# A change to a kernel

A Trainium2 kernel in Tile for eight cores. Each change is traced through the code before it is run; then its result is given, and at the end why.

## The inputs

From the reference program:

~~~python
kernel_name = 'mk_sandwich_d1_jaxref_r8_185eba'
~~~

The reference program's inputs, by name, type and shape, before any split over the cores:

~~~text
L0_attn_x: bfloat16 [8, 512, 128]
L0_attn_ln1_w: bfloat16 [128]
L0_attn_Wq: bfloat16 [128, 128]
L0_attn_Wk: bfloat16 [128, 128]
L0_attn_Wv: bfloat16 [128, 128]
L0_attn_rel_bias: bfloat16 [32, 16]
L0_attn_scale: bfloat16 [16]
L0_attn_Wo: bfloat16 [128, 128]
L0_attn_ln2_w: bfloat16 [128]
L0_attn_W1: bfloat16 [128, 512]
L0_attn_W2: bfloat16 [512, 128]
L0_ffn_router_w: bfloat16 [8, 128]
L0_ffn_gate_w: bfloat16 [8, 352, 128]
L0_ffn_up_w: bfloat16 [8, 352, 128]
L0_ffn_down_w: bfloat16 [8, 128, 352]
~~~

## The kernel

This version passes the check below.

~~~python
import math
from contextlib import ExitStack
import ml_dtypes
import numpy as np
from concourse import bass, mybir
from concourse.libnrt import (
    PhysicalAddress,
    get_dma_mask_from_physical,
    logical_to_physical_core_id,
)
BF = mybir.dt.bfloat16
F32 = mybir.dt.float32
AF = mybir.ActivationFunctionType
ALU = mybir.AluOpType
AX = mybir.AxisListType
ET = mybir.EngineType
CORES = ("core_a", "core_b", "hbm")
NSYNC = mybir.DependencyInfo(mybir.DependencyClass.NoSync, mybir.DependencyReason.DATA)
def input_shard_spec():
    return {
        "L0_attn_x": (CORES, None, None),
        "L0_ffn_gate_w": (CORES, None, None),
        "L0_ffn_up_w": (CORES, None, None),
        "L0_ffn_down_w": (CORES, None, None),
    }
def _bucket(d):
    if d < 16:
        return d
    return min(16 + int(np.float32(np.log(np.float32(d) / np.float32(16))) / np.float32(math.log(8.0)) * np.float32(16)), 31)
C_ID, C_BLK, C_SEL0, C_MASK = 0, 128, 256, 384
C_END = 388
def _consts():
    a = np.zeros((128, C_END), np.float32)
    p = np.arange(128)
    a[p, C_ID + p] = 1.0
    a[:, C_BLK:C_BLK + 128] = (p[:, None] // 8 == p[None, :] // 8)
    for c in range(4):
        a[:, C_MASK + c] = (p // 8) % 4 == c
    a[:, C_SEL0] = 1.0
    b = np.zeros((32, 256), np.float32)
    for i in range(256):
        b[_bucket(i + 1), i] += 1.0
        b[31, i] -= 1.0
    return [v.astype(ml_dtypes.bfloat16) for v in (a, b)]
def kernel(tc, ins, outs):
    nc = tc.nc
    x = ins["L0_attn_x"]
    out = outs[0]
    ca, cb = _consts()
    ca_d = nc.inline_tensor(ca, name="ca_d")
    cb_d = nc.inline_tensor(cb, name="cb_d")
    def raw(i):
        return i.ins if hasattr(i, "ins") else i
    def dep(frm, to):
        tc.add_manual_dep(raw(frm), raw(to).name, NSYNC, reason="order")
    es = ExitStack()
    with es:
        cp = es.enter_context(tc.sbuf_pool(name="cp", bufs=1))
        wk = es.enter_context(tc.sbuf_pool(name="wk", bufs=2))
        pp = es.enter_context(tc.sbuf_pool(name="pp", bufs=8))
        dr = es.enter_context(tc.tile_pool(name="dr", bufs=1, space=bass.MemoryType.DRAM))
        es2 = ExitStack()
        ps_m = es2.enter_context(tc.psum_pool(name="ps_m", bufs=3))
        ps_s = es2.enter_context(tc.psum_pool(name="ps_s", bufs=2))
        ps_y = es2.enter_context(tc.psum_pool(name="ps_y", bufs=1))
        misc = [ps_m]
        def mtile(shape, dt=F32):
            return misc[0].tile(shape, dt, name="mm", tag="m")
        mine = cp.tile([128, 1152], BF, name="mine")
        every = cp.tile([128, 8, 1152], BF, name="every")
        gb = [cp.tile([128, 8, 256], BF, name=f"gb{h}") for h in range(2)]
        tcc = es.enter_context(tc.collective(replica_groups=[list(range(8))], shared_outs=[every[:], gb[0][:], gb[1][:]], sems=3))
        nc.scalar.preload_act_table_set("natural_log_exp_and_others")
        xs = cp.tile([128, 4, 128], BF, name="xs")
        nc.sync.dma_start(out=xs[:].rearrange("p (h t) d -> p h (t d)", h=2), in_=x[0, :, :].rearrange("(h p t) d -> p h (t d)", h=2, t=2))
        sc32 = cp.tile([32, 16], BF, name="sc32")
        nc.scalar.dma_start(out=sc32[:], in_=ins["L0_attn_scale"][:].partition_broadcast(32))
        relb = cp.tile([32, 16], BF, name="relb")
        nc.scalar.dma_start(out=relb[:], in_=ins["L0_attn_rel_bias"][:, :])
        cst = cp.tile([128, C_END], BF, name="cst")
        nc.sync.dma_start(out=cst[:], in_=ca_d[:, :])
        oh = cp.tile([32, 256], BF, name="oh")
        nc.sync.dma_start(out=oh[:], in_=cb_d[:, :])
        wqkv = cp.tile([128, 3, 128], BF, name="wqkv")
        ln1 = cp.tile([128, 1], BF, name="ln1")
        sch = cp.tile([128, 1], BF, name="sch")
        nc.gpsimd.dma_start(out=ln1[:], in_=ins["L0_attn_ln1_w"][:].unsqueeze(1))
        nc.gpsimd.dma_start(out=wqkv[:, 0, :], in_=ins["L0_attn_Wq"][:, :])
        nc.gpsimd.dma_start(out=wqkv[:, 1, :], in_=ins["L0_attn_Wk"][:, :])
        nc.gpsimd.dma_start(out=sch[:], in_=ins["L0_attn_scale"][:].unsqueeze(1).broadcast_to([16, 8]))
        nc.gpsimd.dma_start(out=wqkv[:, 2, :], in_=ins["L0_attn_Wv"][:, :])
        ga = cp.tile([128, 3, 128], BF, name="ga")
        ua = cp.tile([128, 3, 128], BF, name="ua")
        da = cp.tile([128, 352], BF, name="da")
        wo = cp.tile([128, 128], BF, name="wo")
        w1 = cp.tile([128, 512], BF, name="w1")
        w2 = cp.tile([128, 4, 128], BF, name="w2")
        ln2 = cp.tile([128, 1], BF, name="ln2")
        rw = cp.tile([8, 128], BF, name="rw")
        fm = cp.tile([128, 8], F32, name="fm")
        eps6 = cp.tile([128, 1], F32, name="eps6")
        halfm = cp.tile([128, 2], F32, name="halfm")
        vx = cp.tile([128, 4, 16, 9], BF, name="vx")
        fsb = cp.tile([16, 384], BF, name="fsb")
        fdr = dr.tile([16, 384], BF, name="fdr")
        ee = cp.tile([128, 16, 256], BF, name="ee")
        qm = cp.tile([128, 2, 4, 256], BF, name="qm")
        rbs = cp.tile([32, 16], F32, name="rbs")
        rbh = cp.tile([32, 2, 16], BF, name="rbh")
        st = cp.tile([128, 4, 6], F32, name="st")
        mv = cp.tile([128, 4, 2], F32, name="mv")
        vv = cp.tile([128, 2, 4], F32, name="vv")
        rab = cp.tile([128, 2, 4], F32, name="rab")
        xn = cp.tile([128, 4, 128], BF, name="xn")
        xl = cp.tile([128, 4, 128], F32, name="xl")
        xlb = cp.tile([128, 4, 128], BF, name="xlb")
        xnT = cp.tile([128, 512], BF, name="xnT")
        xr = cp.tile([128, 512], BF, name="xr")
        qn = cp.tile([128, 512], BF, name="qn")
        kn = cp.tile([128, 512], BF, name="kn")
        ktm = cp.tile([128, 4, 512], BF, name="ktm")
        ident = cst[:, C_ID:C_ID + 128]
        blk1 = cst[:, C_BLK:C_BLK + 128]
        perm = lambda a: a.rearrange("b (j c) -> b c j", c=4)
        fap = fdr[:]
        def rev(kb, n):
            a = xnT[:]
            return bass.AP(a.tensor, a.offset + kb * 128 + 127, [list(a.ap[0]), [128, n], [-1, 128]])
        def bns(hf):
            for t in range(2):
                nc.vector.bn_stats(out=st[:, hf * 2 + t, :], in_=xs[:, hf * 2 + t, :])
        def stats(hf):
            bns(hf)
            stats2(hf)
        def stats2(hf):
            for t in range(2):
                nc.vector.bn_aggr(out=mv[:, hf * 2 + t, :], in_=st[:, hf * 2 + t, :])
            h2 = slice(hf * 2, hf * 2 + 2)
            nc.vector.tensor_scalar(out=vv[:, 0, h2], in0=mv[:, h2, 1], scalar1=1.0 + 1e-6, scalar2=1e-11, op0=ALU.mult, op1=ALU.add)
            nc.vector.tensor_scalar(out=vv[:, 1, h2], in0=mv[:, h2, 1], scalar1=1e-5, scalar2=None, op0=ALU.add)
            nc.scalar.activation(out=vv[:, :, h2], in_=vv[:, :, h2], func=AF.Ln)
            nc.scalar.activation(out=rab[:, :, h2], in_=vv[:, :, h2], func=AF.Exp, scale=-0.5)
        def normx(hf):
            for t in range(2):
                b = hf * 2 + t
                nc.vector.tensor_scalar(out=xn[:, b, :], in0=xs[:, b, :], scalar1=mv[:, b, 0:1], scalar2=rab[:, 0, b:b + 1], op0=ALU.subtract, op1=ALU.mult)
            xnp = mtile([128, 2, 128], BF)
            for t in range(2):
                nc.tensor.transpose(out=xnp[:, t, :], in_=xn[:, hf * 2 + t, :], identity=ident)
            return xnp
        def evacx(hf, xnp):
            hs = slice(hf * 256, hf * 256 + 256)
            nc.vector.tensor_scalar(out=xnT[:, hs].rearrange("p (q t) -> p t q", t=2), in0=xnp[:], scalar1=fm[:, 4:5], scalar2=None, op0=ALU.mult)
        def proj(hf):
            hs = slice(hf * 256, hf * 256 + 256)
            qk = mtile([128, 512])
            nc.tensor.matmul(out=qk[:, 0:256], lhsT=wqkv[:, 0, :], rhs=xnT[:, hs], start=True, stop=True)
            nc.tensor.matmul(out=qk[:, 256:512], lhsT=wqkv[:, 1, :], rhs=rev(hf * 2, 2), start=True, stop=True)
            sq = wk.tile([128, 512], BF, name="sq")
            nc.scalar.activation(out=sq[:], in_=qk[:], func=AF.Square)
            sm_ = ps_y.tile([128, 512], F32, name="qs", tag="yp")
            nc.tensor.matmul(out=sm_[:], lhsT=blk1, rhs=sq[:], start=True, stop=True)
            rr = wk.tile([128, 512], F32, name="rr")
            nc.scalar.activation(out=rr[:], in_=sm_[:], func=AF.Ln, bias=eps6[:])
            nc.scalar.activation(out=rr[:], in_=rr[:], func=AF.Exp, scale=-0.5)
            return qk, rr
        def qkn(hf, qk, rr, part=0):
            hs = slice(hf * 256, hf * 256 + 256)
            def ktmask(c):
                nc.vector.tensor_scalar(out=ktm[:, c, hs], in0=kn[:, hs], scalar1=fm[:, c:c + 1], scalar2=None, op0=ALU.mult)
            def knorm():
                nc.vector.tensor_tensor(out=kn[:, hs], in0=qk[:, 256:512], in1=rr[:, 256:512], op=ALU.mult)
            def qnorm():
                nc.vector.scalar_tensor_tensor(out=qn[:, hs], in0=qk[:, 0:256], scalar=fm[:, 6:7], in1=rr[:, 0:256], op0=ALU.mult, op1=ALU.mult)
                for j in range(4):
                    p4 = slice(32 * j, 32 * j + 32)
                    if hf == 0 and j >= 2:
                        nc.scalar.activation(out=qm[p4, hf, j, :], in_=qn[p4, hs], func=AF.Copy)
                    else:
                        nc.vector.tensor_copy(out=qm[p4, hf, j, :], in_=qn[p4, hs])
            if hf == 0:
                qnorm()
                knorm()
                for c in range(4):
                    ktmask(c)
            else:
                qnorm()
                yield
                knorm()
                yield
                for c in range(4):
                    ktmask(c)
                    if c % 2:
                        yield
            yield
        def vproj(hf):
            hs = slice(hf * 256, hf * 256 + 256)
            nc.vector.tensor_copy(out=xr[:, hs].rearrange("p (n k) -> p n k", n=2), in_=rev(hf * 2, 2))
            v_ps = mtile([128, 2, 128])
            for t in range(2):
                nc.tensor.matmul(out=v_ps[:, t, :], lhsT=xr[:, (hf * 2 + t) * 128:(hf * 2 + t + 1) * 128], rhs=wqkv[:, 2, :], start=True, stop=True)
            return v_ps
        def vevac(hf, v_ps):
            nc.vector.tensor_copy(out=vx[:, hf * 2:hf * 2 + 2, :, 0:8], in_=v_ps[:].rearrange("p k (h d) -> p k h d", h=16))
        ms_ = es.enter_context(tc.manual_schedule(engines={ET.DVE, ET.PE, ET.Activation}))
        if True:
            nc.vector.memset(eps6[:], 1e-6)
            nc.vector.memset(halfm[:], -0.5)
            nc.vector.memset(vx[:], 1.0)
            nc.vector.memset(fsb[:, 0:128], 0.0)
            nc.vector.memset(qm[:], 0.0)
            stats(0)
            nc.vector.tensor_tensor(out=rbs[:].rearrange("b (c j) -> b c j", c=4), in0=perm(relb[:]), in1=perm(sc32[:]), op=ALU.mult)
            nc.vector.tensor_copy(out=rbh[:, 0, :], in_=rbs[:])
            nc.vector.tensor_tensor(out=rbh[:, 1, :], in0=rbs[:], in1=rbh[:, 0, :], op=ALU.subtract)
            fps = mtile([16, 256])
            for i in range(2):
                nc.tensor.matmul(out=fps[:], lhsT=rbh[:, i, :], rhs=oh[:], start=i == 0, stop=i == 1)
            nc.scalar.activation(out=fsb[:, 128:384], in_=fps[:], func=AF.Exp)
            nc.sync.dma_start(out=fdr[:], in_=fsb[:])
            for c in range(4):
                src = bass.AP(fap.tensor, fap.offset + c * 4 * 384, [[1, 128], [384, 4], [1, 256]])
                nc.sync.dma_start(out=ee[:, c * 4:c * 4 + 4, :], in_=src)
            xnp0 = normx(0)
            nc.vector.tensor_copy(out=fm[:, 4:5], in_=ln1[:])
            bns(1)
            evacx(0, xnp0)
            stats2(1)
            qk0, rr0 = proj(0)
            nc.vector.tensor_copy(out=fm[:, 0:4], in_=cst[:, C_MASK:C_MASK + 4])
            nc.vector.tensor_copy(out=fm[:, 6:7], in_=sch[:])
            xnp1 = normx(1)
            v0 = vproj(0)
            evacx(1, xnp1)
            vevac(0, v0)
            list(qkn(0, qk0, rr0))
            qk1, rr1 = proj(1)
            v1 = vproj(1)
            vevac(1, v1)
        kv1 = qkn(1, qk1, rr1)
        nc.gpsimd.dma_start(out=wo[:], in_=ins["L0_attn_Wo"][:, :])
        nc.gpsimd.dma_start(out=w1[:], in_=ins["L0_attn_W1"][:, :])
        nc.gpsimd.dma_start(out=w2[:], in_=ins["L0_attn_W2"][:, :].rearrange("(c p) d -> p c d", p=128))
        nc.gpsimd.dma_start(out=ln2[:], in_=ins["L0_attn_ln2_w"][:].unsqueeze(1))
        for t, n in ((ga, "gate_w"), (ua, "up_w")):
            w = ins["L0_ffn_" + n]
            nc.gpsimd.dma_start(out=t[:, 0:2, :], in_=w[0, 0:256, :].rearrange("(c p) h -> p c h", p=128))
            nc.gpsimd.dma_start(out=t[0:96, 2, :], in_=w[0, 256:352, :])
        nc.gpsimd.dma_start(out=da[:], in_=ins["L0_ffn_down_w"][0, :, :])
        nc.gpsimd.dma_start(out=rw[:], in_=ins["L0_ffn_router_w"][:, :])
        for t in range(4):
            nc.gpsimd.tensor_scalar(out=xl[:, t, :], in0=xs[:, t, :], scalar1=mv[:, t, 0:1], scalar2=rab[:, 1, t:t + 1], op0=ALU.subtract, op1=ALU.mult)
        nc.gpsimd.tensor_copy(out=xlb[:], in_=xl[:])
        nc.gpsimd.memset(mine[:, 1024:1152], 0.0)
        nc.gpsimd.memset(mine[:, 352:384], 0.0)
        nc.gpsimd.memset(mine[:, 736:768], 0.0)
        x1 = cp.tile([128, 4, 128], F32, name="x1")
        rT = cp.tile([128, 8], BF, name="rT")
        last_exp = []
        def weights():
            for i, t in ((0, ga), (1, ua)):
                wp = mtile([128, 384], BF)
                for c in range(3):
                    n = 128 if c < 2 else 96
                    nc.tensor.transpose(out=wp[:, c * 128:c * 128 + n], in_=t[0:n, c, :], identity=ident[0:n, 0:n])
                nc.vector.tensor_copy(out=mine[:, i * 384:i * 384 + 352], in_=wp[:, 0:352])
                yield
            wp = mtile([128, 384], BF)
            for c in range(3):
                n = 128 if c < 2 else 96
                nc.tensor.transpose(out=wp[0:n, c * 128:c * 128 + 128], in_=da[:, c * 128:c * 128 + n], identity=ident)
            nc.vector.tensor_copy(out=mine[:, 768:1024], in_=wp[:, 0:256])
            nc.vector.tensor_copy(out=mine[0:96, 1024:1152], in_=wp[0:96, 256:384])
            inc = tcc.remote_dma_broadcast_einops(every[:], mine[:], remote_sem=tcc.sems[0], repeat="R p f -> S p R f")
            tcc.wait_inc(tcc.sems[0], inc, acquire=[every[:]])
            yield
            nc.vector.tensor_copy(out=fm[:, 5:6], in_=ln2[:])
            rtp = mtile([128, 8], BF)
            nc.tensor.transpose(out=rtp[:], in_=rw[:], identity=ident[0:8, 0:8])
            nc.vector.tensor_copy(out=rT[:], in_=rtp[:])
            yield
        def ln_stats(srcs, tag):
            n = len(srcs)
            s6 = wk.tile([128, 2, 6], F32, name="s6" + tag)
            m2 = wk.tile([128, 2, 2], F32, name="m2" + tag)
            ve = wk.tile([128, 2], F32, name="ve" + tag)
            rs = wk.tile([128, 2], F32, name="rs" + tag)
            for t in range(n):
                nc.vector.bn_stats(out=s6[:, t, :], in_=srcs[t])
            for t in range(n):
                nc.vector.bn_aggr(out=m2[:, t, :], in_=s6[:, t, :])
            nc.vector.tensor_scalar(out=ve[:, 0:n], in0=m2[:, 0:n, 1], scalar1=1e-5, scalar2=None, op0=ALU.add)
            nc.gpsimd.tensor_tensor(out=rs[:, 0:n], in0=ve[:, 0:n], in1=halfm[:, 0:n], op=ALU.pow)
            return m2, rs
        units = []
        for hf in range(2):
            if hf:
                for kb in range(2):
                    units += [(hf, kb, c) for c in range(4)]
            for c in (0, 2):
                units += [(hf, 2 * hf, c), (hf, 2 * hf, c + 1), (hf, 2 * hf + 1, c)]
        pts = {}
        sps = {}
        yps = {}
        first = {}
        def S(n):
            hf, kb, c = units[n]
            sp = ps_s.tile([128, 2, 512], F32, name="ss", tag="s")
            sps[n] = sp
            for i in range(2):
                if kb == 2 * hf + 1:
                    nc.tensor.matmul(out=sp[:, i, :], lhsT=ktm[:, c + i, kb * 128:(kb + 1) * 128], rhs=qm[:, hf, :, 128:256], start=True, stop=True)
                else:
                    nc.tensor.matmul(out=sp[:, i, :], lhsT=ktm[:, c, kb * 128:(kb + 1) * 128], rhs=qm[:, hf, 2 * i:2 * i + 2, :], start=True, stop=True)
        def EX(n):
            pt = pp.tile([128, 1024], BF, name="pt", tag="pt")
            pts[n] = pt
            last_exp[:] = [nc.scalar.activation(out=pt[:], in_=sps[n][:].rearrange("p a b -> p (a b)"), func=AF.Exp)]
        def EM(n):
            hf, kb, c = units[n]
            pt = pts[n]
            if kb == 2 * hf + 1:
                nc.vector.tensor_tensor(out=pt[:].rearrange("p (h q) -> p h q", h=8), in0=pt[:].rearrange("p (h q) -> p h q", h=8), in1=ee[:, c * 4:c * 4 + 8, 0:128], op=ALU.mult)
            elif kb == 2 * hf:
                nc.vector.tensor_tensor(out=pt[:].rearrange("p (h q) -> p h q", h=4), in0=pt[:].rearrange("p (h q) -> p h q", h=4), in1=ee[:, c * 4:c * 4 + 4, :], op=ALU.mult)
            elif kb == 1:
                p3 = pt[:].rearrange("p (h q) -> p h q", h=4)[:, :, 0:128]
                nc.vector.tensor_tensor(out=p3, in0=p3, in1=ee[:, c * 4:c * 4 + 4, 128:256], op=ALU.mult)
        def acc_mm(hf, o, l, r):
            mm = nc.tensor.matmul(out=o, lhsT=l, rhs=r, start=hf not in first, stop=False, skip_group_check=True)
            if hf not in first:
                first[hf] = mm
            else:
                dep(mm, first[hf])
        def PV(n):
            hf, kb, c = units[n]
            if hf not in yps:
                yps[hf] = ps_y.tile([128, 2, 16, 9], F32, name="yp", tag="yp")
            for i in range(8):
                if kb == 2 * hf + 1:
                    b, h = 1, 4 * (i % 4) + c + i // 4
                else:
                    b, h = i % 2, 4 * (i // 2) + c
                acc_mm(hf, yps[hf][:, b, h, :], pts[n][:, i * 128:(i + 1) * 128], vx[:, kb, h, :])
            if n == 5:
                for kb in range(4):
                    acc_mm(0, yps[0][:, 0, :, :].rearrange("p h d -> p (h d)"), cst[:, C_SEL0:C_SEL0 + 128], vx[:, kb, :, :].rearrange("p h d -> p (h d)"))
        xhTs, lgs, mxs, dgs = {}, {}, {}, {}
        def post(hf):
            yp = yps[hf]
            b2 = slice(hf * 2, hf * 2 + 2)
            rd = wk.tile([128, 2, 16], F32, name="rd")
            nc.vector.reciprocal(out=rd[:], in_=yp[:, :, :, 8])
            yy = wk.tile([128, 2, 16, 8], BF, name="yy")
            nc.vector.tensor_tensor(out=yy[:], in0=yp[:, :, :, 0:8], in1=rd[:].unsqueeze(3).broadcast_to([128, 2, 16, 8]), op=ALU.mult)
            yield
            yt_ps = mtile([128, 256], BF)
            for t in range(2):
                nc.tensor.transpose(out=yt_ps[:, t * 128:(t + 1) * 128], in_=yy[:, t, :, :].rearrange("p h d -> p (h d)"), identity=ident)
            yT = wk.tile([128, 256], BF, name="yT")
            nc.vector.tensor_copy(out=yT[:], in_=yt_ps[:])
            yield
            y2t_ps = mtile([128, 256])
            for t in range(2):
                nc.tensor.matmul(out=y2t_ps[:, t:256:2], lhsT=xlb[:, hf * 2 + t, :], rhs=ident, start=t == 0, stop=False, skip_group_check=True)
            nc.tensor.matmul(out=y2t_ps[:], lhsT=wo[:], rhs=yT[:], start=False, stop=True, skip_group_check=True)
            y2T = wk.tile([128, 256], BF, name="y2T")
            nc.scalar.activation(out=y2T[:], in_=y2t_ps[:], func=AF.Copy, scale=fm[:, 5:6])
            o_ps = mtile([128, 2, 128])
            for t in range(2):
                nc.tensor.matmul(out=o_ps[:, t, :], lhsT=yT[:, t:256:2], rhs=wo[:], start=True, stop=True)
            yield
            hT = wk.tile([128, 4, 256], BF, name="hT")
            y2 = wk.tile([128, 2, 128], F32, name="y2")
            ssq = wk.tile([128, 2], F32, name="ssq")
            junk = wk.tile([128, 2, 128], F32, name="junk")
            r2 = wk.tile([128, 2], F32, name="r2")
            nc.vector.tensor_tensor(out=y2[:], in0=o_ps[:], in1=xl[:, b2, :], op=ALU.add)
            for t in range(2):
                nc.vector.scalar_tensor_tensor(out=junk[:, t, :], in0=y2[:, t, :], scalar=1.0 / 128, in1=y2[:, t, :], op0=ALU.mult, op1=ALU.mult, accum_out=ssq[:, t:t + 1])
            for g in range(2):
                h_ps = mtile([128, 2, 256])
                for i in range(2):
                    ch = g * 2 + i
                    nc.tensor.matmul(out=h_ps[:, i, :], lhsT=w1[:, ch * 128:(ch + 1) * 128], rhs=y2T[:], start=True, stop=True)
                if g == 1:
                    nc.scalar.activation(out=hT[:, g * 2:g * 2 + 2, :], in_=h_ps[:], func=AF.Relu)
                else:
                    nc.vector.tensor_scalar(out=hT[:, g * 2:g * 2 + 2, :], in0=h_ps[:], scalar1=0.0, scalar2=None, op0=ALU.max)
                yield
            nc.vector.tensor_scalar(out=ssq[:], in0=ssq[:], scalar1=1e-6, scalar2=None, op0=ALU.add)
            nc.gpsimd.tensor_tensor(out=r2[:], in0=ssq[:], in1=halfm[:], op=ALU.pow)
            aa = wk.tile([128, 2, 128], F32, name="aa")
            xm = wk.tile([128, 2, 128], F32, name="xm")
            xhl = wk.tile([128, 2, 2, 128], BF, name="xhl")
            lg = wk.tile([128, 2, 8], F32, name="lg")
            mx = wk.tile([128, 2, 8], F32, name="mx")
            xhT = wk.tile([128, 2, 2, 128], BF, name="xhT")
            xhTs[hf], lgs[hf], mxs[hf] = xhT, lg, mx
            z_ps = mtile([128, 2, 128])
            for t in range(2):
                for ch in range(4):
                    nc.tensor.matmul(out=z_ps[:, t, :], lhsT=hT[:, ch, t:256:2], rhs=w2[:, ch, :], start=ch == 0, stop=ch == 3)
            yield
            for t in range(2):
                nc.vector.scalar_tensor_tensor(out=aa[:, t, :], in0=z_ps[:, t, :], scalar=r2[:, t:t + 1], in1=y2[:, t, :], op0=ALU.mult, op1=ALU.add)
            m2, rs = ln_stats([aa[:, t, :] for t in range(2)], "a")
            yield
            for t in range(2):
                nc.vector.tensor_scalar(out=aa[:, t, :], in0=aa[:, t, :], scalar1=m2[:, t, 0:1], scalar2=None, op0=ALU.subtract)
            for t in range(2):
                nc.vector.scalar_tensor_tensor(out=x1[:, hf * 2 + t, :], in0=aa[:, t, :], scalar=rs[:, t:t + 1], in1=xs[:, hf * 2 + t, :], op0=ALU.mult, op1=ALU.add)
            m2, rs = ln_stats([x1[:, hf * 2 + t, :] for t in range(2)], "b")
            yield
            for t in range(2):
                nc.vector.tensor_scalar(out=xm[:, t, :], in0=x1[:, hf * 2 + t, :], scalar1=m2[:, t, 0:1], scalar2=None, op0=ALU.subtract)
            for t in range(2):
                nc.vector.tensor_scalar(out=xhl[:, t, 0, :], in0=xm[:, t, :], scalar1=rs[:, t:t + 1], scalar2=None, op0=ALU.mult)
            xht_ps = mtile([128, 2, 2, 128], BF)
            for t in range(2):
                nc.vector.scalar_tensor_tensor(out=xhl[:, t, 1, :], in0=xm[:, t, :], scalar=rs[:, t:t + 1], in1=xhl[:, t, 0, :], op0=ALU.mult, op1=ALU.subtract)
            for i in range(2):
                for t in range(2):
                    nc.tensor.transpose(out=xht_ps[:, i, t, :], in_=xhl[:, t, i, :], identity=ident)
            nc.vector.tensor_copy(out=xhT[:], in_=xht_ps[:])
            yield
            l_ps = mtile([128, 2, 8])
            for t in range(2):
                for i in range(2):
                    nc.tensor.matmul(out=l_ps[:, t, :], lhsT=xhT[:, i, t, :], rhs=rT[:], start=i == 0, stop=i == 1)
            nc.vector.tensor_copy(out=lg[:], in_=l_ps[:])
            for t in range(2):
                nc.vector.max(out=mx[:, t, :], in_=lg[:, t, :])
            dl = wk.tile([128, 2, 8], F32, name="dl")
            nc.vector.tensor_tensor(out=dl[:], in0=lg[:], in1=mx[:, :, 0:1].broadcast_to([128, 2, 8]), op=ALU.subtract)
            yield
            ex = wk.tile([128, 2, 8], F32, name="ex")
            th = wk.tile([128, 2, 8], F32, name="th")
            nc.scalar.activation(out=th[:], in_=dl[:], func=AF.Tanh, scale=0.5)
            dn = wk.tile([128, 2, 8], F32, name="dn")
            nc.vector.tensor_scalar(out=dn[:], in0=th[:], scalar1=-1.0, scalar2=1.0, op0=ALU.mult, op1=ALU.add)
            nc.vector.reciprocal(out=dn[:], in_=dn[:])
            nc.vector.scalar_tensor_tensor(out=ex[:], in0=th[:], scalar=1.0, in1=dn[:], op0=ALU.add, op1=ALU.mult)
            sm = wk.tile([128, 2], F32, name="sm")
            nc.vector.tensor_reduce(out=sm[:], in_=ex[:], axis=AX.X, op=ALU.add)
            mk = wk.tile([128, 2, 8], F32, name="mk")
            for t in range(2):
                nc.vector.scalar_tensor_tensor(out=mk[:, t, :], in0=lg[:, t, :], scalar=mx[:, t, 1:2], in1=ex[:, t, :], op0=ALU.is_ge, op1=ALU.mult)
            rsm = wk.tile([128, 2], F32, name="rsm")
            nc.vector.reciprocal(out=rsm[:], in_=sm[:])
            wts = wk.tile([128, 2, 8], BF, name="wts")
            nc.vector.tensor_tensor(out=wts[:], in0=mk[:], in1=rsm[:].unsqueeze(2).broadcast_to([128, 2, 8]), op=ALU.mult)
            dg = wk.tile([128, 2, 8, 128], BF, name="dg")
            dgs[hf] = dg
            for t in range(2):
                nc.gpsimd.affine_select(out=dg[:, t, :, :], in_=wts[:, t, :].unsqueeze(2).broadcast_to([128, 8, 128]), pattern=[[0, 8], [-1, 128]],
                                        compare_op=ALU.is_equal, fill=0.0, base=0, channel_multiplier=1)
            yield
        obs = [cp.tile([128, 2, 128], BF, name=f"ob{h}") for h in range(2)]
        def moe(hf):
            xr_ = xhTs[hf][:, 0, :, :].rearrange("p t k -> p (t k)")
            ob = obs[hf]
            acc = ps_a.tile([128, 2, 128], F32, name="acc")
            hhs = {}
            mos = {}
            mss = {}
            fst = {}
            def gu(p):
                g = ps_g.tile([128, 2, 256], F32, name="g")
                u = ps_u.tile([128, 2, 256], F32, name="u")
                ch = [((2 * p + i) // 3, (2 * p + i) % 3) for i in range(2)]
                for i, (e, c) in enumerate(ch):
                    nc.tensor.matmul(out=g[:, i, :], lhsT=every[:, e, c * 128:(c + 1) * 128], rhs=xr_, start=True, stop=True)
                for i, (e, c) in enumerate(ch):
                    nc.tensor.matmul(out=u[:, i, :], lhsT=every[:, e, 384 + c * 128:384 + (c + 1) * 128], rhs=xr_, start=True, stop=True)
                sg = wk.tile([128, 2, 256], BF, name="sg", bufs=4)
                nc.scalar.activation(out=sg[:], in_=g[:], func=AF.Silu)
                hh = wk.tile([128, 2, 256], BF, name="hh", bufs=5)
                hhs[p] = hh
                if p % 4 == 2:
                    ub = wk.tile([128, 2, 256], BF, name="ub", bufs=2)
                    nc.scalar.activation(out=ub[:], in_=u[:], func=AF.Copy)
                    nc.gpsimd.tensor_tensor(out=hh[:], in0=ub[:], in1=sg[:], op=ALU.mult)
                else:
                    nc.vector.tensor_tensor(out=hh[:], in0=u[:], in1=sg[:], op=ALU.mult)
            def mo(e, c):
                n = 128 if c < 2 else 96
                if c == 0:
                    mos[e] = ps_o.tile([128, 2, 128], F32, name="mo")
                q = e * 3 + c
                for t in range(2):
                    mm = nc.tensor.matmul(out=mos[e][:, t, :], lhsT=hhs[q // 2][0:n, q % 2, t * 128:(t + 1) * 128], rhs=every[0:n, e, 768 + c * 128:768 + (c + 1) * 128],
                                          start=(c == 0 and t == 0), stop=(c == 2), skip_group_check=True)
                    if c == 0 and t == 0:
                        fst[e] = mm
                    elif c == 0:
                        dep(mm, fst[e])
            def ms(e):
                m = wk.tile([128, 2, 128], BF, name="ms", bufs=8)
                mss[e] = m
                nc.scalar.activation(out=m[:], in_=mos[e][:], func=AF.Copy)
            def accu(e):
                for t in range(2):
                    mm = nc.tensor.matmul(out=acc[:, t, :], lhsT=dgs[hf][:, t, e, :], rhs=mss[e][:, t, :], start="a" not in fst, stop=(e == 7), skip_group_check=True)
                    if "a" not in fst:
                        fst["a"] = mm
                    elif e == 0:
                        dep(mm, fst["a"])
            for p in range(14):
                if p < 12:
                    gu(p)
                m = p - 2
                if m >= 0:
                    r, e0 = m % 3, 2 * (m // 3)
                    if r == 0:
                        mo(e0, 0)
                        mo(e0, 1)
                    elif r == 1:
                        mo(e0, 2)
                        ms(e0)
                    else:
                        mo(e0 + 1, 0)
                        mo(e0 + 1, 1)
                        mo(e0 + 1, 2)
                        ms(e0 + 1)
                        accu(e0)
                    if r == 0 and e0 > 0:
                        accu(e0 - 1)
                yield
            accu(7)
            yield
            un = wk.tile([128, 2, 128], F32, name="un")
            m2, rs = ln_stats([acc[:, t, :] for t in range(2)], "c")
            for t in range(2):
                nc.vector.tensor_scalar(out=un[:, t, :], in0=acc[:, t, :], scalar1=m2[:, t, 0:1], scalar2=None, op0=ALU.subtract)
            for t in range(2):
                nc.vector.scalar_tensor_tensor(out=ob[:, t, :], in0=un[:, t, :], scalar=rs[:, t:t + 1], in1=x1[:, hf * 2 + t, :], op0=ALU.mult, op1=ALU.add)
            send(hf, ob)
            yield
        def send(hf, ob):
            obf = ob[:].rearrange("p t d -> p (t d)")
            for arm in tc.SwitchCoreId([ET.Pool, ET.SP], n=512):
                rank = arm.logical % 8
                me = int(arm) % 128
                if rank == 0:
                    tot = 0
                    for r in range(1, 8):
                        s = logical_to_physical_core_id(arm.logical + r, arm.node_id_4, trn_type="TRN2")
                        tot += bin(get_dma_mask_from_physical(s, me)).count("1")
                    nc.sync.dma_start(out=out[0, hf * 256:(hf + 1) * 256, :].rearrange("(p t) d -> p (t d)", t=2), in_=obf)
                    tcc.wait_inc(tcc.sems[1 + hf], tot, acquire=[gb[hf][:]])
                    nc.sync.dma_start(out=out[1:8, hf * 256:(hf + 1) * 256, :].rearrange("r (p t) d -> p r (t d)", t=2), in_=gb[hf][:, 1:8, :])
                else:
                    dst = logical_to_physical_core_id(arm.logical - rank, arm.node_id_4, trn_type="TRN2")
                    pa = PhysicalAddress.from_phys(dst)
                    tcc.remote_dma(gb[hf][:, rank, :], obf, remote_sem=tcc.sems[1 + hf], pid=pa.pnc, routing_id=pa.rid,
                                   dma_engine_mask=get_dma_mask_from_physical(me, dst))
        def adv(g, n=1):
            for _ in range(n):
                next(g, None)
        W = weights()
        P0 = None
        for k in range(20):
            S(k)
            EX(k)
            if k == 2:
                adv(kv1)
            if k >= 1:
                EM(k - 1)
            if k == 6:
                PV(3)
                PV(4)
            elif k == 7:
                PV(5)
            elif k == 8:
                pass
            elif k == 9:
                PV(6)
                PV(7)
            elif k >= 10:
                PV(k - 2)
            elif k >= 3:
                PV(k - 3)
            if k in (4, 6, 7, 8):
                adv(kv1)
            if 5 <= k <= 8:
                adv(W)
            if k == 8:
                P0 = post(0)
            if k >= 8:
                adv(P0)
        EM(19)
        for n in (18, 19):
            PV(n)
        es2.close()
        def pool(n, b):
            return es.enter_context(tc.psum_pool(name=n, bufs=b, reuse_waits="tile"))
        misc[0] = pool("ps_m2", 2)
        ps_o = pool("ps_o", 1)
        ps_a = pool("ps_a", 1)
        ps_g = pool("ps_g", 2)
        ps_u = pool("ps_u", 2)
        P1 = post(1)
        adv(P1)
        adv(P0)
        M0 = moe(0)
        for m in range(14):
            adv(M0)
            adv(P1)
        M1 = moe(1)
        adv(M1)
        adv(M0)
        adv(M1)
        adv(M0)
        for m in range(20):
            adv(M1)
~~~

## The check

Each version is built for the chip and then run in the instruction-level simulator with its race detector on. The run must end, and the outputs must be finite and agree with the reference within bounds. A version can fail by a data race, a semaphore race, a deadlock, NaN or inf, wrong values, a read of memory that it has not written, or a refusal by the build. The simulator fills memory that was never written with NaN and refuses most reads of bytes that still belong to an earlier tile. Tile gives a tile its slot at its first write; tiles of one tag take their slots in the order in which the code first writes them, while other ready work may be reordered; a deadlock over slots is found when the kernel is built.

## Change 1, to the kernel above

~~~diff
--- before.py
+++ after.py
@@ -98,6 +98,8 @@
         ln2 = cp.tile([128, 1], BF, name="ln2")
         rw = cp.tile([8, 128], BF, name="rw")
         fm = cp.tile([128, 8], F32, name="fm")
+        idf = cp.tile([128, 128], F32, name="idf")
+        ec = cp.tile([128, 16], F32, name="ec")
         eps6 = cp.tile([128, 1], F32, name="eps6")
         halfm = cp.tile([128, 2], F32, name="halfm")
         vx = cp.tile([128, 4, 16, 9], BF, name="vx")
@@ -151,20 +153,27 @@
         def evacx(hf, xnp):
             hs = slice(hf * 256, hf * 256 + 256)
             nc.vector.tensor_scalar(out=xnT[:, hs].rearrange("p (q t) -> p t q", t=2), in0=xnp[:], scalar1=fm[:, 4:5], scalar2=None, op0=ALU.mult)
+        qks, rrs = {}, {}
         def proj(hf):
             hs = slice(hf * 256, hf * 256 + 256)
             qk = mtile([128, 512])
+            qks[hf] = qk
             nc.tensor.matmul(out=qk[:, 0:256], lhsT=wqkv[:, 0, :], rhs=xnT[:, hs], start=True, stop=True)
             nc.tensor.matmul(out=qk[:, 256:512], lhsT=wqkv[:, 1, :], rhs=rev(hf * 2, 2), start=True, stop=True)
             sq = wk.tile([128, 512], BF, name="sq")
             nc.scalar.activation(out=sq[:], in_=qk[:], func=AF.Square)
+            yield
             sm_ = ps_y.tile([128, 512], F32, name="qs", tag="yp")
+            rr = wk.tile([128, 512], F32, name="rr")
+            rrs[hf] = rr
             nc.tensor.matmul(out=sm_[:], lhsT=blk1, rhs=sq[:], start=True, stop=True)
-            rr = wk.tile([128, 512], F32, name="rr")
             nc.scalar.activation(out=rr[:], in_=sm_[:], func=AF.Ln, bias=eps6[:])
-            nc.scalar.activation(out=rr[:], in_=rr[:], func=AF.Exp, scale=-0.5)
-            return qk, rr
-        def qkn(hf, qk, rr, part=0):
+            for i in range(2):
+                c = slice(i * 256, i * 256 + 256)
+                nc.scalar.activation(out=rr[:, c], in_=rr[:, c], func=AF.Exp, scale=-0.5)
+            yield
+        def qkn(hf):
+            qk, rr = qks[hf], rrs[hf]
             hs = slice(hf * 256, hf * 256 + 256)
             def ktmask(c):
                 nc.vector.tensor_scalar(out=ktm[:, c, hs], in0=kn[:, hs], scalar1=fm[:, c:c + 1], scalar2=None, op0=ALU.mult)
@@ -206,6 +215,7 @@
         if True:
             nc.vector.memset(eps6[:], 1e-6)
             nc.vector.memset(halfm[:], -0.5)
+            nc.vector.memset(ec[:], math.e)
             nc.vector.memset(vx[:], 1.0)
             nc.vector.memset(fsb[:, 0:128], 0.0)
             nc.vector.memset(qm[:], 0.0)
@@ -226,18 +236,16 @@
             bns(1)
             evacx(0, xnp0)
             stats2(1)
-            qk0, rr0 = proj(0)
+            list(proj(0))
             nc.vector.tensor_copy(out=fm[:, 0:4], in_=cst[:, C_MASK:C_MASK + 4])
             nc.vector.tensor_copy(out=fm[:, 6:7], in_=sch[:])
             xnp1 = normx(1)
             v0 = vproj(0)
             evacx(1, xnp1)
             vevac(0, v0)
-            list(qkn(0, qk0, rr0))
-            qk1, rr1 = proj(1)
-            v1 = vproj(1)
-            vevac(1, v1)
-        kv1 = qkn(1, qk1, rr1)
+            list(qkn(0))
+            pj1 = proj(1)
+            next(pj1)
         nc.gpsimd.dma_start(out=wo[:], in_=ins["L0_attn_Wo"][:, :])
         nc.gpsimd.dma_start(out=w1[:], in_=ins["L0_attn_W1"][:, :])
         nc.gpsimd.dma_start(out=w2[:], in_=ins["L0_attn_W2"][:, :].rearrange("(c p) d -> p c d", p=128))
@@ -248,6 +256,7 @@
             nc.gpsimd.dma_start(out=t[0:96, 2, :], in_=w[0, 256:352, :])
         nc.gpsimd.dma_start(out=da[:], in_=ins["L0_ffn_down_w"][0, :, :])
         nc.gpsimd.dma_start(out=rw[:], in_=ins["L0_ffn_router_w"][:, :])
+        nc.gpsimd.tensor_copy(out=idf[:], in_=ident)
         for t in range(4):
             nc.gpsimd.tensor_scalar(out=xl[:, t, :], in0=xs[:, t, :], scalar1=mv[:, t, 0:1], scalar2=rab[:, 1, t:t + 1], op0=ALU.subtract, op1=ALU.mult)
         nc.gpsimd.tensor_copy(out=xlb[:], in_=xl[:])
@@ -255,7 +264,7 @@
         nc.gpsimd.memset(mine[:, 352:384], 0.0)
         nc.gpsimd.memset(mine[:, 736:768], 0.0)
         x1 = cp.tile([128, 4, 128], F32, name="x1")
-        rT = cp.tile([128, 8], BF, name="rT")
+        rT = cp.tile([128, 8], F32, name="rT")
         last_exp = []
         def weights():
             for i, t in ((0, ga), (1, ua)):
@@ -274,7 +283,6 @@
             inc = tcc.remote_dma_broadcast_einops(every[:], mine[:], remote_sem=tcc.sems[0], repeat="R p f -> S p R f")
             tcc.wait_inc(tcc.sems[0], inc, acquire=[every[:]])
             yield
-            nc.vector.tensor_copy(out=fm[:, 5:6], in_=ln2[:])
             rtp = mtile([128, 8], BF)
             nc.tensor.transpose(out=rtp[:], in_=rw[:], identity=ident[0:8, 0:8])
             nc.vector.tensor_copy(out=rT[:], in_=rtp[:])
@@ -325,7 +333,7 @@
                 nc.vector.tensor_tensor(out=pt[:].rearrange("p (h q) -> p h q", h=4), in0=pt[:].rearrange("p (h q) -> p h q", h=4), in1=ee[:, c * 4:c * 4 + 4, :], op=ALU.mult)
             elif kb == 1:
                 p3 = pt[:].rearrange("p (h q) -> p h q", h=4)[:, :, 0:128]
-                nc.vector.tensor_tensor(out=p3, in0=p3, in1=ee[:, c * 4:c * 4 + 4, 128:256], op=ALU.mult)
+                nc.gpsimd.tensor_tensor(out=p3, in0=p3, in1=ee[:, c * 4:c * 4 + 4, 128:256], op=ALU.mult)
         def acc_mm(hf, o, l, r):
             mm = nc.tensor.matmul(out=o, lhsT=l, rhs=r, start=hf not in first, stop=False, skip_group_check=True)
             if hf not in first:
@@ -345,7 +353,7 @@
             if n == 5:
                 for kb in range(4):
                     acc_mm(0, yps[0][:, 0, :, :].rearrange("p h d -> p (h d)"), cst[:, C_SEL0:C_SEL0 + 128], vx[:, kb, :, :].rearrange("p h d -> p (h d)"))
-        xhTs, lgs, mxs, dgs = {}, {}, {}, {}
+        xhTs, dgs = {}, {}
         def post(hf):
             yp = yps[hf]
             b2 = slice(hf * 2, hf * 2 + 2)
@@ -365,7 +373,10 @@
                 nc.tensor.matmul(out=y2t_ps[:, t:256:2], lhsT=xlb[:, hf * 2 + t, :], rhs=ident, start=t == 0, stop=False, skip_group_check=True)
             nc.tensor.matmul(out=y2t_ps[:], lhsT=wo[:], rhs=yT[:], start=False, stop=True, skip_group_check=True)
             y2T = wk.tile([128, 256], BF, name="y2T")
-            nc.scalar.activation(out=y2T[:], in_=y2t_ps[:], func=AF.Copy, scale=fm[:, 5:6])
+            if hf == 0:
+                nc.vector.tensor_scalar(out=y2T[:], in0=y2t_ps[:], scalar1=fm[:, 5:6], scalar2=None, op0=ALU.mult)
+            else:
+                nc.scalar.activation(out=y2T[:], in_=y2t_ps[:], func=AF.Copy, scale=fm[:, 5:6])
             o_ps = mtile([128, 2, 128])
             for t in range(2):
                 nc.tensor.matmul(out=o_ps[:, t, :], lhsT=yT[:, t:256:2], rhs=wo[:], start=True, stop=True)
@@ -377,13 +388,16 @@
             r2 = wk.tile([128, 2], F32, name="r2")
             nc.vector.tensor_tensor(out=y2[:], in0=o_ps[:], in1=xl[:, b2, :], op=ALU.add)
             for t in range(2):
-                nc.vector.scalar_tensor_tensor(out=junk[:, t, :], in0=y2[:, t, :], scalar=1.0 / 128, in1=y2[:, t, :], op0=ALU.mult, op1=ALU.mult, accum_out=ssq[:, t:t + 1])
+                if hf == 0:
+                    nc.vector.scalar_tensor_tensor(out=junk[:, t, :], in0=y2[:, t, :], scalar=1.0 / 128, in1=y2[:, t, :], op0=ALU.mult, op1=ALU.mult, accum_out=ssq[:, t:t + 1])
+                else:
+                    nc.scalar.activation(out=junk[:, t, :], in_=y2[:, t, :], func=AF.Square, scale=128.0 ** -0.5, accum_out=ssq[:, t:t + 1])
             for g in range(2):
                 h_ps = mtile([128, 2, 256])
                 for i in range(2):
                     ch = g * 2 + i
                     nc.tensor.matmul(out=h_ps[:, i, :], lhsT=w1[:, ch * 128:(ch + 1) * 128], rhs=y2T[:], start=True, stop=True)
-                if g == 1:
+                if (hf == 1) or g == 1:
                     nc.scalar.activation(out=hT[:, g * 2:g * 2 + 2, :], in_=h_ps[:], func=AF.Relu)
                 else:
                     nc.vector.tensor_scalar(out=hT[:, g * 2:g * 2 + 2, :], in0=h_ps[:], scalar1=0.0, scalar2=None, op0=ALU.max)
@@ -391,12 +405,12 @@
             nc.vector.tensor_scalar(out=ssq[:], in0=ssq[:], scalar1=1e-6, scalar2=None, op0=ALU.add)
             nc.gpsimd.tensor_tensor(out=r2[:], in0=ssq[:], in1=halfm[:], op=ALU.pow)
             aa = wk.tile([128, 2, 128], F32, name="aa")
-            xm = wk.tile([128, 2, 128], F32, name="xm")
-            xhl = wk.tile([128, 2, 2, 128], BF, name="xhl")
+            xh = wk.tile([128, 2, 128], F32, name="xh")
             lg = wk.tile([128, 2, 8], F32, name="lg")
             mx = wk.tile([128, 2, 8], F32, name="mx")
-            xhT = wk.tile([128, 2, 2, 128], BF, name="xhT")
-            xhTs[hf], lgs[hf], mxs[hf] = xhT, lg, mx
+            xhT = wk.tile([128, 256], BF, name="xhT")
+            xhf = wk.tile([128, 256], F32, name="xhf")
+            xhTs[hf] = xhT
             z_ps = mtile([128, 2, 128])
             for t in range(2):
                 for ch in range(4):
@@ -413,34 +427,25 @@
             m2, rs = ln_stats([x1[:, hf * 2 + t, :] for t in range(2)], "b")
             yield
             for t in range(2):
-                nc.vector.tensor_scalar(out=xm[:, t, :], in0=x1[:, hf * 2 + t, :], scalar1=m2[:, t, 0:1], scalar2=None, op0=ALU.subtract)
-            for t in range(2):
-                nc.vector.tensor_scalar(out=xhl[:, t, 0, :], in0=xm[:, t, :], scalar1=rs[:, t:t + 1], scalar2=None, op0=ALU.mult)
-            xht_ps = mtile([128, 2, 2, 128], BF)
-            for t in range(2):
-                nc.vector.scalar_tensor_tensor(out=xhl[:, t, 1, :], in0=xm[:, t, :], scalar=rs[:, t:t + 1], in1=xhl[:, t, 0, :], op0=ALU.mult, op1=ALU.subtract)
-            for i in range(2):
-                for t in range(2):
-                    nc.tensor.transpose(out=xht_ps[:, i, t, :], in_=xhl[:, t, i, :], identity=ident)
+                nc.vector.tensor_scalar(out=xh[:, t, :], in0=x1[:, hf * 2 + t, :], scalar1=m2[:, t, 0:1], scalar2=rs[:, t:t + 1], op0=ALU.subtract, op1=ALU.mult)
+            yield
+            xht_ps = mtile([128, 256])
+            for t in range(2):
+                nc.tensor.transpose(out=xht_ps[:, t * 128:(t + 1) * 128], in_=xh[:, t, :], identity=idf[:])
             nc.vector.tensor_copy(out=xhT[:], in_=xht_ps[:])
+            nc.scalar.activation(out=xhf[:], in_=xht_ps[:], func=AF.Copy)
             yield
             l_ps = mtile([128, 2, 8])
             for t in range(2):
-                for i in range(2):
-                    nc.tensor.matmul(out=l_ps[:, t, :], lhsT=xhT[:, i, t, :], rhs=rT[:], start=i == 0, stop=i == 1)
+                nc.tensor.matmul(out=l_ps[:, t, :], lhsT=xhf[:, t * 128:(t + 1) * 128], rhs=rT[:], start=True, stop=True)
             nc.vector.tensor_copy(out=lg[:], in_=l_ps[:])
             for t in range(2):
                 nc.vector.max(out=mx[:, t, :], in_=lg[:, t, :])
             dl = wk.tile([128, 2, 8], F32, name="dl")
             nc.vector.tensor_tensor(out=dl[:], in0=lg[:], in1=mx[:, :, 0:1].broadcast_to([128, 2, 8]), op=ALU.subtract)
-            yield
             ex = wk.tile([128, 2, 8], F32, name="ex")
-            th = wk.tile([128, 2, 8], F32, name="th")
-            nc.scalar.activation(out=th[:], in_=dl[:], func=AF.Tanh, scale=0.5)
-            dn = wk.tile([128, 2, 8], F32, name="dn")
-            nc.vector.tensor_scalar(out=dn[:], in0=th[:], scalar1=-1.0, scalar2=1.0, op0=ALU.mult, op1=ALU.add)
-            nc.vector.reciprocal(out=dn[:], in_=dn[:])
-            nc.vector.scalar_tensor_tensor(out=ex[:], in0=th[:], scalar=1.0, in1=dn[:], op0=ALU.add, op1=ALU.mult)
+            nc.gpsimd.tensor_tensor(out=ex[:].rearrange("p t e -> p (t e)"), in0=ec[:], in1=dl[:].rearrange("p t e -> p (t e)"), op=ALU.pow)
+            yield
             sm = wk.tile([128, 2], F32, name="sm")
             nc.vector.tensor_reduce(out=sm[:], in_=ex[:], axis=AX.X, op=ALU.add)
             mk = wk.tile([128, 2, 8], F32, name="mk")
@@ -458,13 +463,14 @@
             yield
         obs = [cp.tile([128, 2, 128], BF, name=f"ob{h}") for h in range(2)]
         def moe(hf):
-            xr_ = xhTs[hf][:, 0, :, :].rearrange("p t k -> p (t k)")
+            xr_ = xhTs[hf][:]
             ob = obs[hf]
             acc = ps_a.tile([128, 2, 128], F32, name="acc")
             hhs = {}
             mos = {}
             mss = {}
             fst = {}
+            onpool = (1, 4, 7, 10) if hf == 0 else (2, 7)
             def gu(p):
                 g = ps_g.tile([128, 2, 256], F32, name="g")
                 u = ps_u.tile([128, 2, 256], F32, name="u")
@@ -477,9 +483,13 @@
                 nc.scalar.activation(out=sg[:], in_=g[:], func=AF.Silu)
                 hh = wk.tile([128, 2, 256], BF, name="hh", bufs=5)
                 hhs[p] = hh
-                if p % 4 == 2:
+                ub = None
+                if p in onpool:
                     ub = wk.tile([128, 2, 256], BF, name="ub", bufs=2)
                     nc.scalar.activation(out=ub[:], in_=u[:], func=AF.Copy)
+                return u, ub, sg, hh
+            def gate(p, u, ub, sg, hh):
+                if p in onpool:
                     nc.gpsimd.tensor_tensor(out=hh[:], in0=ub[:], in1=sg[:], op=ALU.mult)
                 else:
                     nc.vector.tensor_tensor(out=hh[:], in0=u[:], in1=sg[:], op=ALU.mult)
@@ -508,7 +518,9 @@
                         dep(mm, fst["a"])
             for p in range(14):
                 if p < 12:
-                    gu(p)
+                    a4 = gu(p)
+                    yield
+                    gate(p, *a4)
                 m = p - 2
                 if m >= 0:
                     r, e0 = m % 3, 2 * (m // 3)
@@ -560,9 +572,15 @@
                 next(g, None)
         W = weights()
         P0 = None
+        kv1 = None
         for k in range(20):
             S(k)
             EX(k)
+            if k == 0:
+                next(pj1)
+                kv1 = qkn(1)
+                v1 = vproj(1)
+                vevac(1, v1)
             if k == 2:
                 adv(kv1)
             if k >= 1:
@@ -572,25 +590,31 @@
                 PV(4)
             elif k == 7:
                 PV(5)
+                P0 = post(0)
+                adv(P0)
             elif k == 8:
                 pass
             elif k == 9:
                 PV(6)
                 PV(7)
-            elif k >= 10:
+            elif 10 <= k < 12:
                 PV(k - 2)
+            elif k == 12:
+                pass
+            elif k >= 13:
+                PV(k - 3)
             elif k >= 3:
                 PV(k - 3)
-            if k in (4, 6, 7, 8):
+            if k == 4:
+                nc.vector.tensor_copy(out=fm[:, 5:6], in_=ln2[:])
+            if k in (4, 9, 10):
                 adv(kv1)
-            if 5 <= k <= 8:
+            if 9 <= k <= 12:
                 adv(W)
-            if k == 8:
-                P0 = post(0)
-            if k >= 8:
+            if k >= 8 and k not in (15, 17, 19):
                 adv(P0)
         EM(19)
-        for n in (18, 19):
+        for n in (17, 18, 19):
             PV(n)
         es2.close()
         def pool(n, b):
@@ -601,16 +625,22 @@
         ps_g = pool("ps_g", 2)
         ps_u = pool("ps_u", 2)
         P1 = post(1)
+        adv(P0)
         adv(P1)
         adv(P0)
         M0 = moe(0)
-        for m in range(14):
+        for m in range(26):
             adv(M0)
-            adv(P1)
+            if m < 2:
+                adv(P0)
+            if m % 2 == 0 and m not in (14, 18):
+                adv(P1)
         M1 = moe(1)
-        adv(M1)
+        adv(M1, 2)
         adv(M0)
-        adv(M1)
+        adv(P1)
+        adv(M1, 2)
         adv(M0)
-        for m in range(20):
+        adv(P1, 4)
+        for m in range(40):
             adv(M1)
~~~

### Trace

1. The hunks, in order.
- New cp tiles `idf` [128,128] F32 and `ec` [128,16] F32.
- `proj` becomes a generator with two segments. It fills `qks`, `rrs` and splits its Exp into column halves.
- `qkn(hf)` reads those dicts.
- `ec` is memset to e.
- `proj(1)` is split around S(0)/EX(0); `vproj(1)` and `vevac(1)` move into k==0.
- `idf` is copied on gpsimd. `rT` becomes F32. The `fm[:,5:6]` write moves to k==4.
- `EM` for kb==1 moves to gpsimd.
- `post`: engine choice depends on hf; F32 transpose `xh`→`xht_ps`; `xhT` BF plus `xhf` F32; softmax through pow; one more segment.
- `moe`: gu/gate split by a yield; new `onpool` sets.
- Main loop: new positions for PV, kv1, W, P0, P1, M0, M1.

2. `proj`/`qkn` data. Does any reader come before its writer? `list(proj(0))` runs both segments, so qks[0] and rrs[0] exist before `list(qkn(0))`. For hf 1, the first `next(pj1)` issues the qk matmuls and Square; the second, at k=0 after EX(0), issues `sm_`, Ln and both Exp halves (0:256, 256:512). `kv1` first runs at k=2. Its segments are qnorm, knorm, masks 0–1, masks 2–3, at k=2, 4, 9, 10. Units 0–5 are hf 0; 6–13 are hf 1 with kb 0 and 1; 14–19 use kb 2 and 3. S(6) reads qm hf 1, written at k=2. S(14) reads ktm columns 256:384, part of the half 256:512 that is finished at k=10. The four advances suffice, because the fifth old one executed nothing.

3. Tag "m" of the first pool, 3 slots. First writes: fps, xnp0, qk0, xnp1, v0, qk1, v1, then yt_ps at k=8. Even if qk1 takes qk0's slot, that slot's readers ended in `list(qkn(0))`. qk1 stays live until knorm at k=4, and only v1 is allocated meanwhile. At k=9 the order is wp, y2t_ps, o_ps; o_ps is held to k=10, where wp and h_ps use the other two slots. No slot waits on a later instruction.

4. Tag "yp", one slot. sm_(1) is written at k=0 and freed by Ln; yps[0] is first written by PV(0) at k=3; yps[1] by PV(6) at k=9. Is yps[0] fully read by then? At k=7, `PV(5)` with its SEL0 matmuls runs, then `P0 = post(0); adv(P0)` reads it with reciprocal and tensor_tensor. Those lines precede PV(6), and SEL0 reads vx blocks 2 and 3, evacuated at k=0.

5. PV coverage: k=3,4,5 give 0,1,2; k=6 gives 3,4; k=7 gives 5; k=9 gives 6,7; k=10,11 give 8,9; k=13..19 give 10..16; the tail gives 17,18,19. Each occurs once, after its EM. Live pt tiles peak at about four or five, under 8.

6. gpsimd EM for n=10..13. Operands pt and ee are SBUF BF, legal for GpSimd, which the Trainium skill bars only from PSUM. PV(10) at k=13 follows EM(10) at k=11 and the dependency from Pool to PE is tracked. Each core multiplies its own partitions, and pt came from ScalarE, so the skill's warning that consecutive Pool instructions do not order the Q7 cores is not engaged.

7. W segments fall at k=9,10,11,12; the broadcast is at k=11 after all of `mine` is written (memsets on gpsimd, three copies on DVE). If the receive wait sits on Pool ahead of EM(11), does a ring of cores arise? Each core's send precedes its wait and needs only ops up to k=11, so every send can complete. `every` is first read in moe. `rT` is written at k=12, and `fm[:,5:6]` at k=4, before `post(0)`'s third segment at k=9.

8. `post(0)` segments: 1 at k=7, 2–8 at k=8..14, 9 (`xh`) at 16, 10 (`xht_ps`) at 18, 11 (`l_ps`, `ex`) and 12 (`dg`) after the loop. Segment 11 now allocates from ps_m2 before `adv(P1)` reads yps[1]. Could l_ps need yps[1]'s bank? That would block, since `lg` on DVE precedes the reciprocal. Old pools: ps_m 3 banks, ps_s 4, ps_y 1. New: ps_m2 2, ps_o 1, ps_a 1, ps_g 2, ps_u 2. In opening order yp is the last bank, ps_m2 lies on old ps_m banks, and the last bank goes to ps_u's second slot, written by gu(1) after segment 1 of P1. No cycle.

9. F32 path. Transpose input, identity and output are all F32; `idf` is written on gpsimd from `ident` long before. `l_ps` has F32 on both sides. Its two start=True matmuls use disjoint columns and accumulate nothing further; per the Trainium skill, the flag clears bits and leaves the data. DVE and ScalarE both read xht_ps's bank, a pair Tile serializes within a tensor.

10. Arithmetic. ex = e^dl with dl ≤ 0, equal to the old (1+tanh(d/2))/(1−tanh(d/2)); base and 16-column shapes agree. Square with scale 128^-0.5 gives y²/128 summed into ssq, equal to the old 1/128 product. xhT column t*128+k matches the old flattening.

11. `moe` now needs 26 advances for p=0..13; the loop gives exactly 26. P1: one before, then even m except 14 and 18, i.e. 13−2=11, reaching segment 12 at m=24. So xhTs[1] and dgs[1] are complete before M1 starts. M1's four advances cover p=0 and 1; M0's remaining two do accu(7) and the statistics and send. M1's acc is first written at p=4, after M0's acc was read. u(p) is read in gate(p), before gu(p+1). ub feeds Pool from SBUF, and hh for pair p−2 exists before mo reads it.

12. Space: +576 bytes for idf and ec; wk loses xhl, th, dn and half of xhT while gaining xhf. Net shrinkage.

13. The riskiest new access is l_ps written ahead of the yps[1] read; the bank order of `misc[0] = pool("ps_m2", 2)` closes it. The Pool EM and the pow softmax are ordered and equivalent. The forecast is that the version passes.

Verdict before the run: it passes the check (chance of passing: 84 in 100).

### Result

The version passed the check.

## Why change 1 passed

A near version read memory that it had not written, or went out of bounds:

~~~text
concourse.bass_interp.WorkerFailure: Worker process crashed during simulation: 1 (exit code 1), 2 (exit code 1), 3 (exit code 1), 4 (exit code 1), 5 (exit code 1), 6 (exit code 1), 7 (exit code 1), 8 (exit code 1)
Worker 1 raised RuntimeError: Attempt to read data for sbuf tensor fm_148 (id: 26) accessed memory that's uninitialized
(The other workers' errors are in this exception's `raised`, and on stderr.)
~~~

From that version to this one:

~~~diff
--- before.py
+++ after.py
@@ -284,5 +284,4 @@
             tcc.wait_inc(tcc.sems[0], inc, acquire=[every[:]])
             yield
-            nc.vector.tensor_copy(out=fm[:, 5:6], in_=ln2[:])
             rtp = mtile([128, 8], BF)
             nc.tensor.transpose(out=rtp[:], in_=rw[:], identity=ident[0:8, 0:8])
@@ -607,4 +606,6 @@
             elif k >= 3:
                 PV(k - 3)
+            if k == 4:
+                nc.vector.tensor_copy(out=fm[:, 5:6], in_=ln2[:])
             if k in (4, 9, 10):
                 adv(kv1)
~~~

The near version broke at `fm[:, 5:6]`. `post(0)` now reads it as `scalar1=fm[:, 5:6]` in its third segment. `adv(P0)` runs once at k=7 and again at k=8 and k=9, so that read is issued at k=9.

In the near version the only write of the column, `nc.vector.tensor_copy(out=fm[:, 5:6], in_=ln2[:])`, sat in the fourth segment of `weights()`. With `if 9 <= k <= 12: adv(W)` it is issued at k=12, three trips after the read. Both instructions are on DVE, which the code puts under `manual_schedule`. The later write could not feed the earlier read, so the scalar came from unwritten bytes. The message names `fm` as uninitialized but not the column. Column 5 follows from the diff: the two versions differ only in where that column is written, and this version passes.

Here `if k == 4:` issues the write five trips before the read. The kernel before the change was safe because W ran at 5 to 8, writing at k=8, while `post(0)` reached its third segment at k=10.

The rule comes from the code and the message: the write must precede the read in issue order. Otherwise the simulator rejects most such reads of unwritten bytes, as it did the one of `fm[:, 5:6]`.

On a chip. No chip run of this version is shown, and a pass in the simulator leaves that open.

The trace in hindsight. The forecast was right. Step 7 decided it: "`fm[:,5:6]` at k=4, before `post(0)`'s third segment at k=9", which recounts correctly and is the near version's fault.

Step 7 is false in one count: "three copies on DVE". `mine` gets four: two from the loop, then `768:1024` and `1024:1152`. Its ordering conclusion holds. Its doubt about a wait on Pool falls away, because `wait_inc` by default executes nothing and holds no engine.

Step 3 ("qk1 takes qk0's slot") and step 8 (bank order from opening order) rest on an unprinted allocator. The pass settles only that no deadlock was found; the bank assignment itself is not shown. Step 13 named `l_ps` as the riskiest access, while the near run points to `fm`. Step 11's "u(p) is read in gate(p)" is too broad: for p in `onpool`, `gu(p)` itself copies `u` into `ub`, and `gate` reads `ub`, not `u`; the read still comes before gu(p+1).

To carry over. When generator advances are retimed, recount the trip at which each shared column is written and the trip at which another generator first reads it, as for `fm[:, 5:6]` between `weights()` and `post(0)`.
